# Tile rooms of the expert phase: 21 shared rooms that also hold the result, in place of 16 row slots and a separate output buffer

A Trainium2 kernel in raw Bass, reviewed for correctness before it was run.

## The reference

~~~python
import numpy as np
import jax
import jax.numpy as jnp
def _softmax(x, axis=-1):
    return jax.nn.softmax(x, axis=axis)
def _gelu(x):
    return jax.nn.gelu(x, approximate=True)
def _silu(x):
    return jax.nn.silu(x)
def _sigmoid(x):
    return jax.nn.sigmoid(x)
def _layernorm(x, axis=-1, eps=1e-05):
    m = jnp.mean(x, axis=axis, keepdims=True)
    v = jnp.var(x, axis=axis, keepdims=True)
    return (x - m) / jnp.sqrt(v + eps)
def _scatter_add(tgt, idx, src, axis=0):
    return tgt.at[idx].add(src)
def _segment_sum(src, seg, n):
    return jax.ops.segment_sum(src, seg, n)
kernel_name = 'mk_adaln_d1_jaxref_r8_cde214'
def setup_inputs(seed: int=0):
    np.random.seed(seed)
    _w = jnp.asarray
    def _L0_attn_setup():
        import math
        import jax, jax.numpy as jnp
        import numpy as np
        N_HEADS = 16
        D_EMBED = 128
        key = jax.random.key(seed)
        ks = jax.random.split(key, 5)
        b, l, d = (2, 256, D_EMBED)
        return {'x': jax.random.normal(ks[0], (b, l, d), dtype=jnp.float32), 'w_in': jax.random.normal(ks[1], (3 * d, d), dtype=jnp.float32) * 0.02, 'b_in': jax.random.normal(ks[2], (3 * d,), dtype=jnp.float32) * 0.02, 'w_out': jax.random.normal(ks[3], (d, d), dtype=jnp.float32) * 0.02, 'b_out': jax.random.normal(ks[4], (d,), dtype=jnp.float32) * 0.02}
    _L0_attn_in = _L0_attn_setup()
    def _L0_ffn_setup():
        import jax, jax.numpy as jnp
        import numpy as np
        B, S, D, E, F = (2, 256, 128, 14, 256)
        key = jax.random.key(seed)
        k = jax.random.split(key, 4)
        h = jax.random.normal(k[0], (B, S, D), dtype=jnp.float32)
        router_w = jax.random.normal(k[1], (D, E), dtype=jnp.float32) * 0.02
        w1 = jax.random.uniform(k[2], (E, D, F), dtype=jnp.float32, minval=-1.0, maxval=1.0) * float(np.sqrt(6.0 / D))
        w2 = jax.random.uniform(k[3], (E, F, D), dtype=jnp.float32, minval=-1.0, maxval=1.0) * float(np.sqrt(6.0 / F))
        b1 = jnp.zeros((E, F), dtype=jnp.float32)
        b2 = jnp.zeros((E, D), dtype=jnp.float32)
        return {'h': h, 'router_w': router_w, 'w1': w1, 'b1': b1, 'w2': w2, 'b2': b2}
    _L0_ffn_in = _L0_ffn_setup()
    _L0_c = _w((lambda *s: np.random.randn(*s).astype(np.float32) * 0.05)(32, 128))
    _L0_wmod = _w((lambda *s: np.random.randn(*s).astype(np.float32) * 0.05)(128, 6 * 128) * 128 ** (-0.5))
    _d = {'L0_attn_x': _L0_attn_in['x'], 'L0_attn_w_in': _L0_attn_in['w_in'], 'L0_attn_b_in': _L0_attn_in['b_in'], 'L0_attn_w_out': _L0_attn_in['w_out'], 'L0_attn_b_out': _L0_attn_in['b_out'], 'L0_ffn_router_w': _L0_ffn_in['router_w'], 'L0_ffn_w1': _L0_ffn_in['w1'], 'L0_ffn_b1': _L0_ffn_in['b1'], 'L0_ffn_w2': _L0_ffn_in['w2'], 'L0_ffn_b2': _L0_ffn_in['b2'], 'L0_c': _L0_c, 'L0_wmod': _L0_wmod}
    _x0 = _d['L0_attn_x']
    _d['L0_attn_x'] = jax.random.normal(jax.random.fold_in(jax.random.key(seed), 1), (32, 256, 128), dtype=_x0.dtype)
    del _x0
    return _d
def reference(L0_attn_x, L0_attn_w_in, L0_attn_b_in, L0_attn_w_out, L0_attn_b_out, L0_ffn_router_w, L0_ffn_w1, L0_ffn_b1, L0_ffn_w2, L0_ffn_b2, L0_c, L0_wmod):
    def _L0_attn_ref(x, w_in, b_in, w_out, b_out):
        import math
        import jax, jax.numpy as jnp
        import numpy as np
        N_HEADS = 16
        D_EMBED = 128
        b, l, d = x.shape
        h = N_HEADS
        scale = 1.0 / math.sqrt(d // h)
        x_proj = (x @ w_in.T + b_in).reshape(b, l, h, -1)
        q, k, v = jnp.split(x_proj, 3, axis=-1)
        att = jnp.einsum('blhd,bmhd->blmh', q, k) * scale
        att = jax.nn.softmax(att, axis=2)
        opt = jnp.einsum('blmh,blhd->blhd', att, v).reshape(b, l, d)
        return opt @ w_out.T + b_out
    def _L0_ffn_ref(h, router_w, w1, b1, w2, b2):
        import jax, jax.numpy as jnp
        import numpy as np
        B, S, D, E, F = (2, 256, 128, 14, 256)
        Bb, Ss, Dd = h.shape
        x = h.reshape(-1, Dd)
        logits = x @ router_w
        assignments = jnp.argmax(logits, axis=-1)
        probs = jax.nn.softmax(logits, axis=-1)
        weights = jnp.take_along_axis(probs, assignments[:, None], axis=1)[:, 0]
        hid = jnp.einsum('nd,edf->nef', x, w1) + b1
        hid = jax.nn.gelu(hid, approximate=False)
        all_out = jnp.einsum('nef,efd->ned', hid, w2) + b2
        sel = jnp.take_along_axis(all_out, assignments[:, None, None], axis=1)[:, 0, :]
        moe_out = (sel * weights[:, None]).reshape(Bb, Ss, Dd)
        return moe_out
    x = L0_attn_x
    mod = (_silu(L0_c) @ L0_wmod).reshape(L0_c.shape[0], 6, 1, -1)
    sa, ca, ga, sb, cb, gb = (mod[:, 0], mod[:, 1], mod[:, 2], mod[:, 3], mod[:, 4], mod[:, 5])
    ga = (2 * (ga >= 0) - 1) * jnp.maximum(jnp.abs(ga), 0.25)
    gb = (2 * (gb >= 0) - 1) * jnp.maximum(jnp.abs(gb), 0.25)
    h = _layernorm(x, axis=-1) * (1 + ca) + sa
    x = x + ga * _L0_attn_ref(h, L0_attn_w_in, L0_attn_b_in, L0_attn_w_out, L0_attn_b_out)
    h = _layernorm(x, axis=-1) * (1 + cb) + sb
    x = x + gb * _L0_ffn_ref(h, L0_ffn_router_w, L0_ffn_w1, L0_ffn_b1, L0_ffn_w2, L0_ffn_b2)
    return x
_drawn_inputs = setup_inputs
def setup_inputs(seed=0):
    import zlib
    import numpy as np
    out = dict(_drawn_inputs(seed))
    spreads = {'L0_ffn_b1': (0.0, 2.0), 'L0_ffn_b2': (0.0, 2.0)}
    factors = {'L0_attn_w_in': 4.175, 'L0_attn_b_in': 8.0, 'L0_attn_w_out': 4.152, 'L0_attn_b_out': 8.0}
    for name, (base, spread) in spreads.items():
        noise = np.random.default_rng([zlib.crc32(name.encode()), seed]).standard_normal(out[name].shape)
        drawn = base * np.exp(spread * noise) if base else spread * noise
        out[name] = jnp.asarray(drawn.astype(out[name].dtype))
    for name, factor in factors.items():
        out[name] = (out[name] * factor).astype(out[name].dtype)
    return out
~~~

## The kernel before

This version passed the check below.

Parts that the change does not touch are left out, as marked.

~~~python
from contextlib import ExitStack
import concourse.bass as bass
from concourse import mybir
from concourse.alu_op_type import AluOpType as ALU
F32 = mybir.dt.float32
BF16 = mybir.dt.bfloat16
I32 = mybir.dt.int32
ACT = mybir.ActivationFunctionType
AX_X = mybir.AxisListType.X
ds = bass.ds
P = 128
D = 128
B = 32
L = 256
LT = L // P
T = B * LT
NTOK = B * L
H = 16
DH = D // H
E = 14
F = 256
FH = F // P
SCALE = float(DH) ** -0.5
EPS = 1e-5
PAIRS = 8
RING = 3
HALF = H // 2
assert PAIRS * 4 == LT * H
Q_PART = [0, 1, 2, 0, 1, 0]
K_PART = [0, 0, 0, 1, 1, 2]
COMBOS = len(Q_PART)
ROWS = 8
ROOM = NTOK + P
PAD_AT = E * ROOM
H2, X2, GW, ID = 0, D, 2 * D, 3 * D
ROW = 3 * D + 1
OUT = D + 1
SLOTS = 16
NT = T + E - 1
TURNS = NT // SLOTS
WHOLE = T - (E - 1)
SHARED = NT - WHOLE
PACKED = T - WHOLE
SHARED_COL = 52
assert SHARED_COL >= WHOLE and SHARED_COL * 4 % 16 == 0 and SHARED_COL + SHARED <= (TURNS + 1) * SLOTS
EARLY = 12
EARLY_AT = 24
EARLY_STEP = 2
MAP_AT = EARLY_AT - 7
PRIMED = 4
FIRST = 2
LATE = 3
AT_W1, AT_W2, AT_OUT = 2, 4, 5
MAP_TURNED = 7
SHARED_AT = 12
SHARED_TURNED = SHARED_AT + 16
FIRST_SHARED = 36
FILLS_FIRST = 6
FILLS_FROM = 16
BUFS = 4
BUFS_W1 = 6
W1X = F + FH
X_LATE = 12
X_CHUNKS = [(0, 1), (1, 2), (2, 4), (4, 8)] + [(8 + 2 * n, 10 + 2 * n) for n in range(X_LATE)]
MODROWS = 4
MOD_GA, MOD_SCALE, MOD_SHIFT, MOD_GB = range(MODROWS)
BIAS_PARTS = 3
# ... lines 68 to 99 left out
class Group:
    def __init__(self, n):
        self.n = n
        self.batches = (2 * n, 2 * n + 1) if n < PAIRED else (PAIRED + n,)
        self.tiles = slice(2 * LT - LT * len(self.batches), 2 * LT)
    def at(self, b):
        first = self.tiles.start + LT * self.batches.index(b)
        return slice(first, first + LT)
def group_of(b):
    return Group(b // 2 if b < 2 * PAIRED else b - PAIRED)
PAIRED = 14
GROUPS = B - PAIRED
RING_MOD = 8
RING_ROWS = 6
RING_H = 6
def marking(b):
    return Group(b.n // 2 - 2) if b.n % 2 == 0 and 4 <= b.n < 2 * PAIRED + 2 else None
def placing(b):
    return Group(b.n // 2 - 2) if b.n % 2 == 1 and 5 <= b.n < 2 * PAIRED + 2 else None
def whole(b):
    return Group(b.n - 2 * PAIRED - 2 + PAIRED - 1) if b.n >= 2 * PAIRED + 2 else None
def leaving(b):
    late = b.n - 2 * PAIRED - 2
    return (b.n - 5,) if late < 0 else (b.n - 5 + late, b.n - 4 + late)
PADS = [(0, 6), (6, 8), (8, 10), (10, 12), (12, 14), (14, E + 1)]
def over_batches(iteration, drain):
# ... lines 126 to 130 left out
def over_tiles(step, begin, lag):
    for j in range(begin, NT + lag):
        step(j, j % SLOTS, j // SLOTS)
def visits():
    whole_ones, shared_ones = iter(range(WHOLE)), iter(range(SHARED))
    between = WHOLE - FIRST_SHARED + PACKED
    order = []
    for q in range(NT):
        k = q - FIRST_SHARED
        is_shared = k >= between or (k >= 0 and (k + 1) * PACKED // between > k * PACKED // between)
        order.append((None, next(shared_ones)) if is_shared else (next(whole_ones), None))
    return order
VISITS = visits()
AT_VISIT = [q for q, (f, v) in enumerate(VISITS) if f is not None]
def whole_of(q):
    return VISITS[q][0] if 0 <= q < NT else None
def shared_of_visit(q):
    return VISITS[q][1] if 0 <= q < NT else None
def whole_reload(q):
    f = whole_of(q)
    return min(SLOTS, WHOLE - f) if f is not None and f >= EARLY and (f - EARLY) % SLOTS == 0 else 0
def shared_reload(q):
    v = shared_of_visit(q)
    return min(SLOTS, SHARED - v) if v is not None and v % SLOTS == 0 else 0
def by_act(q):
    v = shared_of_visit(q)
    return v is not None and v % 2 == 1
def fetched(q):
    return sum(1 for k in range(q + 1) if not by_act(k)), sum(1 for k in range(q + 1) if by_act(k))
def merged_by(k):
    return min(k + E, 2 * k + 2)
def stores():
    order, packed = [], 0
    for q in range(NT):
        f, v = VISITS[q]
        if f is not None:
            order.append((f, None))
        while packed < PACKED and v is not None and merged_by(packed) == v + 1:
            order.append((None, packed))
            packed += 1
    return order
STORES = stores()
assert len(STORES) == T
def early_slots(b):
    first = EARLY_STEP * (b.n - EARLY_AT)
    return range(first, first + EARLY_STEP) if 0 <= first < EARLY else ()
def build_adaln_attention_moe(nc, x, w_qkv, b_qk, b_v, w_out, b_out, router_w, w1x, w2, b2, c_t, wmod,
                              ident, before, expert_row, first_row, tile_numbers, token_numbers, out):
    with ExitStack() as ctx:
        def sb(name, shape, dt=F32):
            return ctx.enter_context(nc.sbuf_tensor(name, shape, dt))
        def ps(name, shape, dt=F32):
            return ctx.enter_context(nc.psum_tensor(name, shape, dt))
        def sem(name):
            return ctx.enter_context(nc.semaphore(name))
        def dram(name, shape, dt=F32):
            return nc.dram_tensor(name, shape, dt, kind="Internal").ap()
        mod_rows = dram("mod_rows", (B, MODROWS * D))
        bias_dram = dram("bias_dram", (BIAS_PARTS, B * D), BF16)
        early_dram = dram("early_dram", (2, EARLY), I32)
        parts_dram = dram("parts_dram", (2, 2, 3, P, L), BF16)
        table = dram("table", (PAD_AT + ROOM, ROW))
        x_tiles = x.rearrange("b (t p) d -> p (b t) d", p=P)
        out_rows = out.rearrange("b l d -> (b l) d")
        ident_s = sb("ident_s", [P, P])
        before_s = sb("before_s", [P, P], BF16)
        before_f = sb("before_f", [P, P])
# ... lines 198 to 208 left out
        b2_s = sb("b2_s", [P, E, D])
        expert_s = sb("expert_s", [P, 3, E])
        c_s = sb("c_s", [P, B])
        silu_s = sb("silu_s", [P, 3, B])
        wmod_s = sb("wmod_s", [P, 6 * D])
        mod_s = sb("mod_s", [B, 6 * D])
        rows_out = sb("rows_out", [B, MODROWS, D])
        bias_f = sb("bias_f", [B, 2, D])
        bias_out = sb("bias_out", [B, BIAS_PARTS, D], BF16)
        bias_rows = sb("bias_rows", [BIAS_PARTS, B, D], BF16)
        mod_tmp = sb("mod_tmp", [B, 3, 2 * D])
        shift_a = sb("shift_a", [P, B])
        scale_a = sb("scale_a", [P, B])
        minus_half = sb("minus_half", [P, 2 * LT])
        eps_s = sb("eps_s", [P, 2 * LT])
        table_first = sb("table_first", [P, 6])
        pad_tile = sb("pad_tile", [P, ROW])
        x_s = sb("x_s", [P, T, D])
        out_room = sb("out_room", [P, SLOTS, D])
        q_stack = [sb(f"q_stack{p}", [P, HALF, L], BF16) for p in range(2)]
        k_stack = [sb(f"k_stack{p}", [P, HALF, L], BF16) for p in range(2)]
        bn1 = sb("bn1", [P, LT, 6])
        bn2 = sb("bn2", [P, LT, 6])
        mv = sb("mv", [P, 2, LT, 2])
        rstd = sb("rstd", [P, 2, 2 * LT])
        xhat1 = [sb(f"xhat1_{p}", [P, LT, D]) for p in range(2)]
        xhat2 = sb("xhat2", [P, LT, D])
        h_t = [sb(f"h_t{r}", [P, L]) for r in range(RING_H)]
        qk = sb("qk", [P, 2, L])
        rest = sb("rest", [P, 2, L])
        parts = sb("parts", [P, 2, 2, 3, L], BF16)
        neg_max = sb("neg_max", [P, 2, LT * H])
        exp_sum = sb("exp_sum", [P, 2, LT * H])
        inverse = sb("inverse", [P, LT * H])
        att = sb("att", [P, LT, D])
        att_t = sb("att_t", [P, L])
        mod_b = [sb(f"mod_b{r}", [P, MODROWS, D]) for r in range(RING_MOD)]
# ... lines 246 to 248 left out
        h2_t = sb("h2_t", [P, L])
        rows = [sb(f"rows{r}", [P, LT, ROW]) for r in range(RING_ROWS)]
        logit_s = sb("logit_s", [P, 2 * LT, E])
        top = sb("top", [P, 2 * LT])
# ... lines 253 to 259 left out
        place = sb("place", [P, 2, 2 * LT, E])
        place_i = [sb(f"place_i{r}", [P, 2 * LT], I32) for r in range(RING_ROWS)]
        next_row = sb("next_row", [P, E])
        token_id = sb("token_id", [P, LT], I32)
        count_f = sb("count_f", [P, 8, E])
        count_i = sb("count_i", [P, 2, E], I32)
        tile_no = sb("tile_no", [NT, 2])
        shared_no = sb("shared_no", [SHARED, 4])
# ... lines 268 to 273 left out
        map_f = sb("map_f", [NT, 4])
        rest_i = sb("rest_i", [SHARED, 4, E], I32)
        rest_f = sb("rest_f", [SHARED, 4, E])
        spans = sb("spans", [SHARED, E])
# ... lines 278 to 281 left out
        shared_p = sb("shared_p", [SHARED, 6, 2 * E])
        shared_f = sb("shared_f", [SHARED, 2, 6])
        edges = sb("edges", [SHARED, 2, SHARED], BF16)
        from_low = sb("from_low", [P, SHARED])
        mine = sb("mine", [P, SHARED], I32)
        packed = sb("packed", [P, PACKED, OUT], I32)
        first_row_of = sb("first_row_of", [NT, E])
        early_i = sb("early_i", [NT, 2, E], I32)
        early_f = sb("early_f", [NT, 5, E])
        early_k = sb("early_k", [EARLY, 2, E])
        early_col = sb("early_col", [EARLY, 4])
        early_out = sb("early_out", [EARLY, 2], I32)
        partition = sb("partition", [P, 2])
        expert_now = sb("expert_now", [1, (TURNS + 1) * SLOTS], I32)
        tile_row = sb("tile_row", [1, (TURNS + 1) * SLOTS], I32)
        end_row = sb("end_row", [1, E], I32)
        packed_now = sb("packed_now", [1, 2 * SLOTS], I32)
        rows_in = [x_room[:, s * ROW:s * ROW + ROW] for s in range(SLOTS)]
        x_t = sb("x_t", [P, BUFS, P])
        w1_ring = sb("w1_ring", [P, BUFS, W1X])
        after_rows = SLOTS * ROW
        w1_e = [w1_ring[:, k, :] for k in range(BUFS)]
        w1_e += [x_room[:, after_rows + k * W1X:after_rows + k * W1X + W1X] for k in range(BUFS_W1 - BUFS)]
        hid = sb("hid", [P, BUFS, FH, P])
        y_biased_s = sb("y_biased_s", [P, 2, D])
        y_gated_s = sb("y_gated_s", [P, 2, D])
        out_s = [out_room[:, s, :] for s in range(SLOTS)]
        scores = ps("scores", [P, RING, 1024])
        side_a = ps("side_a", [P, 512])
        side_b = ps("side_b", [P, 512])
        xhat_p = side_a[:, 0:L]
        att_p = side_a[:, 0:L]
        v_p = side_a[:, L:2 * L]
        x2_p = side_a[:, 0:L]
        h2_turn = side_b[:, 0:L]
        logit_p = side_b[:, L:L + LT * E]
        rank_p = side_b[:, L + 32:L + 32 + (2 * LT + 1) * E].rearrange("p (t e) -> p t e", e=E)
        first_qk = [scores[:, 2, 512:512 + L], scores[:, 1, 0:L]]
        hidden = [scores[:, 2, m * 512:m * 512 + F] for m in range(2)]
        expert_out = [scores[:, 0, m * 512:m * 512 + D] for m in range(2)]
        map_out = [side_a[0:1, n * NT:n * NT + WHOLE - EARLY] for n in range(2)]
        shared_out = [side_b[0:1, n * SHARED:n * SHARED + SHARED] for n in range(3)]
        edges_p = side_b[:, L:L + 2 * SHARED].rearrange("p (k v) -> p k v", k=2)
        turned = [scores[:, 1, m * 512:m * 512 + P] for m in range(2)]
        c_loaded = sem("c_loaded")
        wmod_loaded = sem("wmod_loaded")
# ... lines 328 to 421 left out
        LOADS_IN = 10
        SETS = 4
        LOADS_STACK = 2 * COMBOS
        LOADS_QK = 2
        LOADS_MOE = 3 * E // 2
        block = ctx.enter_context(nc.Block())
        def load_many(eng, row, at, n, low, high):
            return nc.values_load_multi_w_load_instructions(
                row[0:1, ds(at, n)], (eng.engine,), min_val=low, max_val=high,
# ... lines 431 to 443 left out
        def load_stacks_by(eng, p, sides):
            for side in sides:
                to, part_of = ((q_stack, Q_PART), (k_stack, K_PART))[side]
                for n, part in enumerate(part_of):
                    src = parts_dram[p, side, part].rearrange("(c g) t -> c (g t)", g=HALF)
                    eng.dma_start(to[p][n:P:ROWS, :, :].rearrange("c g t -> c (g t)"), src).then_inc(stacked[p], 16)
        @block.sync
        def _(sp):
# ... lines 452 to 471 left out
            def pad_front(n):
                first, end = PADS[n]
                sp.dma_start(table.rearrange("(e r) c -> r e c", r=ROOM)[0:P, first:end, :],
                             pad_tile[:, :].rearrange("p (o c) -> p o c", o=1).broadcast_to([P, end - first, ROW])).then_inc(pad_stored, 16)
            sp.wait_ge(pad_set, 1)
            pad_front(0)
# ... lines 478 to 487 left out
            def load_late(b):
# ... lines 489 to 491 left out
                if 0 <= k < E // 2:
                    e = slice(2 * k, 2 * k + 2)
                    if kind == 0:
                        sp.dma_start(w1x_s[:, e, :], w1x[:, e, :]).then_inc(w_moe_loaded, 16)
                        sp.dma_start(b2_s[:, e, :], b2[:, 2 * k * D:(2 * k + 2) * D].broadcast_to([P, 2 * D])).then_inc(w_moe_loaded, 16)
                    else:
                        sp.dma_start(w2_s[:, e, :, :], w2[:, e, :, :]).then_inc(w_moe_loaded, 16)
            def load_mod(b):
                r = b.slot(RING_MOD)
                sp.dma_start(mod_b[r][:, :, :], mod_rows[ds(b.n, 1), :].broadcast_to([P, MODROWS * D])).then_inc(mod_b_loaded[r], 16)
            early_rows = []
            def load_early(b):
# ... lines 504 to 506 left out
                for r in range(RING_ROWS):
                    sp.wait_ge(scattered[r], 16 * LT * len(range(r, b.n - 5, RING_ROWS)))
                sp.wait_ge(x2_ready, -(-EARLY * ROW // (LT * D)))
                for s in early_slots(b):
                    sp.dma_start(rows_in[s][:, :], table[ds(early_rows[s], P), :]).then_inc(rows_loaded[s], 16)
            def iteration(b):
                if early_slots(b):
# ... lines 514 to 547 left out
                    fill_end(e)
            ends = []
            def fill_end(e):
                sp.dma_start(table[ds(ends[e], P), :], pad_tile[:, :]).then_inc(pad_stored, 16)
            over_batches(iteration, fill_ends)
            sp.wait_ge(map_ready, 1)
            whole_rows, shared_rows = [None] * EARLY, []
            for r in range(RING_ROWS):
                sp.wait_ge(scattered[r], 16 * LT * len(range(r, B, RING_ROWS)))
            def load(j, s, turn):
                f, v = VISITS[j]
                if v == 0:
                    sp.wait_ge(map_ready, 2)
                    sp.wait_ge(pad_stored, 16 * (len(PADS) + E))
                if whole_reload(j):
                    whole_rows.extend(load_many(sp, tile_row, f, whole_reload(j), 0, PAD_AT))
                if shared_reload(j):
                    shared_rows.extend(load_many(sp, tile_row, SHARED_COL + v, shared_reload(j), 0, PAD_AT))
                if whole_of(j - SLOTS) is not None:
                    before_it = whole_of(j - SLOTS)
                    sp.wait_ge(out_stored[before_it % SLOTS], 16 * (before_it // SLOTS) + 16)
                elif j >= SLOTS:
                    sp.wait_ge(merged, shared_of_visit(j - SLOTS) + 1)
                row = whole_rows[f] if v is None else shared_rows[v]
                sp.dma_start(rows_in[s][:, :], table[ds(row, P), :]).then_inc(rows_loaded[s], 16)
                e, between = divmod(j - FILLS_FROM, 2)
                if between == 0 and 0 <= e < E - FILLS_FIRST:
                    fill_end(FILLS_FIRST + e)
            over_tiles(load, EARLY, 0)
            for s in range(SLOTS):
                sp.wait_ge(out_stored[s], 16 * len(range(s, WHOLE, SLOTS)))
            sp.wait_ge(packed_stored, 16 * PACKED)
        @block.gpsimd
        def _(pool):
            steps = Steps(pool, pool_steps, pool_held)
            pool.memset(ones_s[:, :], 1.0).then_inc(consts_set, 1)
            pool.memset(minus_half[:, :], -0.5).then_inc(consts_set, 1)
            pool.memset(eps_s[:, :], EPS).then_inc(consts_set, 1)
            pool.memset(one_hot[:, :, :], 0.0).then_inc(consts_set, 1)
            pool.memset(pad_tile[:, :], 0.0).then_inc(pad_set, 1)
            for stack in (q_stack[1], k_stack[1]):
                pool.memset(stack[:, :, :].bitcast(F32), 0.0).then_inc(stacks_set, 1)
            pool.wait_ge(consts_set, SETS)
# ... lines 591 to 606 left out
            def normalise_x2(b):
                pool.wait_ge(rstd_ready, b.n + 6)
                steps.plain()
                for t in range(LT):
                    last = pool.tensor_scalar(xhat2[:, t, :], rows[b.slot(RING_ROWS)][:, t, X2:X2 + D], mv[:, 1, t, 0:1],
                                              rstd[:, 1, LT + t:LT + t + 1], ALU.subtract, ALU.mult)
                last.then_inc(xhat2_ready, 1)
# ... lines 614 to 624 left out
            def modulate2(b):
                pool.wait_ge(xhat2_ready, b.done())
                steps.then(pool.tensor_tensor(h_scaled[:, :, :], xhat2[:, :, :], mod_row(b, MOD_SCALE), ALU.mult))
                pool.tensor_tensor(rows[b.slot(RING_ROWS)][:, :, H2:H2 + D], h_scaled[:, :, :], mod_row(b, MOD_SHIFT),
                                   ALU.add).then_inc(h2_ready, 1)
            def weigh_rows(b):
                g = group_of(b.n)
                pool.wait_ge(weighed, g.n + 1)
                r, at = b.slot(RING_ROWS), g.at(b.n)
                steps.then(pool.tensor_scalar(rows[r][:, :, ID:ROW].bitcast(I32), token_id[:, :].rearrange("p (t o) -> p t o", o=1),
                                              L * b.n + L, None, ALU.add))
                pool.tensor_tensor(rows[r][:, :, GW:GW + D], mod_row(b, MOD_GB), per_row(weight[g.n % 2][:, at]),
                                   ALU.mult).then_inc(weighted, 1)
            def scatter(b, tiles):
# ... lines 639 to 643 left out
                if b.n < B - LATE:
                    pool.wait_ge(weighted, b.done())
                else:
                    pool.wait_ge(weighted_late, b.n - (B - LATE) + 1)
                steps.plain()
                for t in tiles:
                    pool.indirect_dma_start(table, bass.IndirectOffsetOnAxis(ap=place_i[g.n % RING_ROWS][:, at.start + t:at.start + t + 1], axis=0),
                                            rows[r][:, t, :], None).then_inc(scattered[r], 16)
            root(1)
# ... lines 653 to 658 left out
            def iteration(b):
# ... lines 660 to 676 left out
                for s in early_slots(b):
                    pool.wait_ge(rows_loaded[s], 16)
                for n in leaving(b):
                    if n >= 0:
                        scatter(Batch(n), range(1) if n == B - LATE - 1 else range(LT))
            def drain():
                last = Batch(B - 1)
                attention_rows(last)
                root(B + 4)
                gate(last)
                scatter(last.ago(LATE), range(1, LT))
                scatter(last.ago(2), range(1))
                root(B + 5)
                scatter(last.ago(2), range(1, LT))
                store(0)
                scatter(last.ago(1), range(LT))
                store(1)
                scatter(last, range(LT))
            def store(n):
                q = AT_VISIT[n]
                pool.wait_ge(out_ready, q + 1)
                pool.indirect_dma_start(out_rows, bass.IndirectOffsetOnAxis(ap=rows_in[q % SLOTS][:, ID:ROW].bitcast(I32), axis=0),
                                        out_s[q % SLOTS][:, :], None).then_inc(out_stored[n % SLOTS], 16)
            def store_packed(k):
                pool.wait_ge(merged, merged_by(k))
                pool.indirect_dma_start(out_rows, bass.IndirectOffsetOnAxis(ap=packed[:, k, D:OUT], axis=0),
                                        packed[:, k, 0:D].bitcast(F32), None).then_inc(packed_stored, 16)
            over_batches(iteration, drain)
            for n, k in STORES[FIRST:]:
                if n is not None:
                    store(n)
                else:
                    store_packed(k)
        @block.scalar
        def _(act):
            act.dma_start(wmod_s[:, 0:2 * D], wmod[:, 0:2 * D]).then_inc(wmod_loaded, 16)
            act.dma_start(ident_s[:, :], ident).then_inc(w_qk_loaded, 16)
            act.wait_ge(c_loaded, 16)
            act.activation(silu_s[:, 0, :], c_s[:, :], ACT.Exp, scale=-1.0).then_inc(exp_c, 1)
            act.dma_start(b_qk_s[:, 0, :], b_qk).then_inc(b_qk_loaded, 16)
            act.dma_start(wmod_s[:, 2 * D:6 * D], wmod[:, 2 * D:6 * D]).then_inc(wmod_late_loaded, 16)
# ... lines 718 to 738 left out
            def copy_x(j):
                act.wait_ge(x_turned, j + 1)
                need(act, hid_done, j - BUFS + 1)
                act.copy(x_t[:, j % BUFS, :], turned[j % 2]).then_inc(x_t_ready, 1)
            def gelu(n):
                act.wait_ge(hid_done, n + 1)
# ... lines 745 to 749 left out
            def drain():
# ... lines 751 to 754 left out
                take_att(last)
                act.activation(table_first[:, 0:2], ident_s[:, 0:2], ACT.Gelu)
                for n in range(FIRST):
                    gelu(n)
                act.activation(table_first[:, 2:4], ident_s[:, 0:2], ACT.Exp)
                router_exp(group_of(B - 2))
                copy_x(2)
                copy_x(3)
                router_exp(group_of(B - 1))
                act.activation(table_first[:, 4:6], ident_s[:, 0:2], ACT.Gelu)
            shared_experts = []
            def fetch_shared(j):
                v = shared_of_visit(j)
                need(act, hid_ready, j - BUFS_W1 + 1)
                act.copy(w1_e[j % BUFS_W1], w1x_s[:, ds(shared_experts[v], 1), :].rearrange("p o f -> p (o f)")).then_inc(w1_copied, 1)
            def tile(j, s, turn):
                if shared_of_visit(j) == 0:
                    act.wait_ge(map_ready, 2)
                if shared_reload(j):
                    shared_experts.extend(load_many(act, expert_now, SHARED_COL + shared_of_visit(j), shared_reload(j), 0, E - 1))
                if in_range(j):
                    copy_x(j)
# ... lines 777 to 805 left out
        def _(pe):
# ... lines 807 to 856 left out
            def project_out(b):
# ... lines 858 to 861 left out
                for t in range(LT):
                    to = x2_p[:, t * P:t * P + P]
                    pe.matmul(to, ones_s[0:BIAS_PARTS, :], bias_rows[:, b.n, :], start=True, stop=False, skip_group_check=True)
                    last = pe.matmul(to, opt_t[:, t * P:t * P + P], w_gated[:, :], start=False, stop=True, skip_group_check=True)
                last.then_inc(projected, 1)
            def turn_h2(b):
                pe.wait_ge(h2_ready, b.done())
                pe.wait_ge(qk_ready, b.done(4))
                if not b.ago(-4).there():
                    need(pe, counted, b.n - PAIRED)
                for t in range(LT):
                    last = pe.transpose(h2_turn[:, t * P:t * P + P], rows[b.slot(RING_ROWS)][:, t, H2:H2 + D], ident_s[:, :])
                last.then_inc(h2_turned, 1)
            def route(b):
# ... lines 876 to 936 left out
            def load_experts(at, n):
                (whole_experts if at < WHOLE else shared_experts).extend(load_many(pe, expert_now, at, n, 0, E - 1))
            def expert_of(q):
                f, v = VISITS[q]
                return whole_experts[f] if v is None else shared_experts[v]
            def turn_map():
                pe.wait_ge(map_set, 2)
                for n, column in enumerate((0, 2)):
                    last = pe.matmul(map_out[n], map_f[0:WHOLE - EARLY, column:column + 1], ident_s[0:WHOLE - EARLY, 0:WHOLE - EARLY],
                                     start=True, stop=True)
                last.then_inc(map_turned, 1)
            def turn_shared():
                pe.wait_ge(map_set, 3)
                for n in range(3):
                    pe.matmul(shared_out[n], shared_f[:, 1, n:n + 1], ident_s[0:SHARED, 0:SHARED], start=True, stop=True)
                pe.matmul(edges_p, ones_s[0:SHARED, :], edges[:, :, :], start=True, stop=True).then_inc(map_turned, 1)
            def turn_tile(j):
                s = j % SLOTS
                pe.wait_ge(rows_loaded[s], 16 * (j // SLOTS) + 16)
                need(pe, x_t_ready, j - 1)
                pe.transpose(turned[s % 2], rows_in[s][:, H2:H2 + D], ident_s[:, :]).then_inc(x_turned, 1)
            def expand(n):
                pe.wait_ge(x_t_ready, n + 1)
                from_dve, from_act = fetched(n)
                pe.wait_ge(w1_ready, from_dve)
                need(pe, w1_copied, from_act)
                need(pe, hid_ready, n - 1)
                for f in range(FH):
                    last = pe.matmul(hidden[n % 2][:, f * P:f * P + P], w1_e[n % BUFS_W1][:, f * P:f * P + P],
                                     x_t[:, n % BUFS, :], start=True, stop=True)
                last.then_inc(hid_done, 1)
            def contract(n):
                pe.wait_ge(hid_ready, n + 1)
                need(pe, y_biased, n - 1)
                for f in range(FH):
                    last = pe.matmul(expert_out[n % 2], hid[:, n % BUFS, f, :], w2_s[:, ds(expert_of(n), 1), f, :],
                                     start=(f == 0), stop=(f == FH - 1))
                last.then_inc(y_done, 1)
            def tile(j, s, turn):
                if j == MAP_TURNED:
                    turn_map()
                if j == EARLY:
                    pe.wait_ge(map_ready, 1)
                if shared_of_visit(j) == 0:
                    pe.wait_ge(map_ready, 2)
                if whole_reload(j):
                    load_experts(whole_of(j), whole_reload(j))
                if shared_reload(j):
                    load_experts(SHARED_COL + shared_of_visit(j), shared_reload(j))
                if in_range(j):
                    turn_tile(j)
                if PRIMED <= j - AT_W1 < NT:
                    expand(j - AT_W1)
                if PRIMED < j < 2 * PRIMED:
                    contract(j - AT_W2 + 1)
                elif j > 2 * PRIMED:
                    contract(j - AT_W2)
                if j == SHARED_TURNED:
# ... lines 995 to 1039 left out
        def _(dve):
# ... lines 1041 to 1053 left out
            def x_row(b, t):
                return x_s[:, ds(LT * b.n + t, 1), :].rearrange("p t d -> p (t d)")
            def x2_row(b, t):
                return rows[b.slot(RING_ROWS)][:, t, X2:X2 + D]
# ... lines 1058 to 1123 left out
            def residual(b):
# ... lines 1125 to 1127 left out
                dve.tensor_tensor(rows[r][:, :, X2:X2 + D], x2_p.rearrange("p (t d) -> p t d", t=LT),
                                  x_s[:, ds(LT * b.n, LT), :], ALU.add).then_inc(x2_ready, 1)
            def bcast(v):
                return v.rearrange("p (t o) -> p t o", o=1).broadcast_to([P, v.shape[1], E])
# ... lines 1132 to 1199 left out
            dve.tensor_copy(ident_qk[:, :].rearrange("p (e d g) -> p e d g", e=2, d=DH),
                            ident_s[:, :].rearrange("p (e g d) -> p e d g", e=2, g=HALF)).then_inc(weights_scaled, 1)
            for n in range(2):
                dve.tensor_scalar(w_qk_s[:, n, :].rearrange("p (e d g) -> p e d g", e=2, d=DH),
# ... lines 1204 to 1481 left out
            n_all = early_f[0:SHARED, 2, E - 1:E]
            def summed_below(to, v):
                each = v.rearrange("p (o e) -> p o e", o=1).broadcast_to([SHARED, E, E])
                steps.then(dve.tensor_tensor(tiles_below[0:SHARED, :, :], below_it[0:SHARED, :, :], each, ALU.mult))
                step["shared"] = steps.did(dve.tensor_reduce(to, tiles_below[0:SHARED, :, :], AX_X, ALU.add))
            def shared_rest():
                dve.tensor_copy(bounds[:, :, 0, :], early_f[0:SHARED, 1:3, :])
# ... lines 1489 to 1543 left out
            def shared_edges():
# ... lines 1545 to 1549 left out
                steps.then(dve.tensor_scalar(shared_f[:, 1, 3:5], shared_f[:, 0, 3:5], shared_no[:, 3:4], None, ALU.add))
                for k in range(2):
                    last = dve.tensor_scalar(edges[:, k, :], ident_s[0:SHARED, 0:SHARED], shared_f[:, 1, 3 + k:4 + k], None, ALU.mult)
                last.then_inc(map_set, 1)
            def take_shared():
                dve.wait_ge(map_turned, 2)
                steps.then(dve.tensor_scalar(from_low[:, :], edges_p[:, 0, :], partition[:, 1:2], -1.0, ALU.is_le, ALU.mult))
                dve.scalar_tensor_tensor(out=mine[:, :], in0=edges_p[:, 1, :], scalar=partition[:, 1:2], in1=from_low[:, :],
                                         op0=ALU.is_gt, op1=ALU.mult)
                dve.tensor_copy(expert_now[:, SHARED_COL:SHARED_COL + SHARED], shared_out[0])
                dve.tensor_scalar(tile_row[:, SHARED_COL:SHARED_COL + SHARED], shared_out[1], float(PAD_AT), None, ALU.add)
                dve.tensor_copy(packed_now[:, 0:SHARED], shared_out[2]).then_inc(map_ready, 1)
                dve.wait_ge(map_ready, 2)
                steps.plain()
            def fetch_w1(j):
                need(dve, hid_ready, j - BUFS_W1 + 1)
                dve.tensor_copy(w1_e[j % BUFS_W1], w1x_s[:, ds(expert_of(j), 1), :].rearrange("p o f -> p (o f)")).then_inc(w1_ready, 1)
            def bias_y(n):
                k = n % SLOTS
                dve.wait_ge(y_done, n + 1)
                dve.tensor_tensor(y_biased_s[:, k % 2, :], expert_out[k % 2],
                                  b2_s[:, ds(expert_of(n), 1), :].rearrange("p o d -> p (o d)"), ALU.add).then_inc(y_biased, 1)
            def gate_y(n):
                k = n % SLOTS
                dve.wait_ge(y_biased, n + 1)
                dve.tensor_tensor(y_gated_s[:, k % 2, :], y_biased_s[:, k % 2, :], rows_in[k][:, GW:GW + D],
                                  ALU.mult).then_inc(y_gated, 1)
            def out_y(n):
                k = n % SLOTS
                dve.wait_ge(y_gated, n + 1)
                if whole_of(n) is not None:
                    dve.tensor_tensor(out_s[k][:, :], y_gated_s[:, k % 2, :], rows_in[k][:, X2:X2 + D], ALU.add).then_inc(out_ready, 1)
                else:
                    dve.tensor_tensor(rows_in[k][:, GW:GW + D], y_gated_s[:, k % 2, :], rows_in[k][:, X2:X2 + D], ALU.add).then_inc(out_ready, 1)
            def merge(n):
                k, v = n % SLOTS, shared_of_visit(n)
                dve.wait_ge(out_ready, n + 1)
                need(dve, merged, v)
                to = packed[:, ds(packed_at[v], 1), :].rearrange("p o c -> p (o c)")
                dve.scalar_tensor_tensor(out=to, in0=rows_in[k][:, GW:ROW].bitcast(I32), scalar=mine[:, v:v + 1], in1=to,
                                         op0=ALU.bitwise_and, op1=ALU.bitwise_or).then_inc(merged, 1)
            def whole_y(n):
                bias_y(n)
                gate_y(n)
                out_y(n)
            def tile(j, s, turn):
                if j == SHARED_TURNED + 2:
                    take_shared()
                if whole_reload(j + 1):
                    load_experts(whole_of(j + 1), whole_reload(j + 1))
                if shared_reload(j + 1):
                    load_experts(SHARED_COL + shared_of_visit(j + 1), shared_reload(j + 1))
                if shared_reload(j):
                    load_packed(shared_of_visit(j), shared_reload(j))
                if j == MAP_TURNED - 1:
                    take_map()
                n = j - AT_W2
                if shared_of_visit(n) == 0:
                    dve.wait_ge(pad_set, 2)
                if in_range(j + 1) and not by_act(j + 1):
                    fetch_w1(j + 1)
                if FIRST <= n <= PRIMED:
                    whole_y(n)
                elif n > PRIMED:
                    if in_range(n):
                        bias_y(n)
                    if n > PRIMED + 1:
                        out_y(n - 1)
                    if in_range(n):
                        gate_y(n)
                    if shared_of_visit(n - 2) is not None:
                        merge(n - 2)
                steps_shared = (shared_rest, shared_rest_f, shared_places, shared_places_i, shared_split, shared_split_f, shared_spans,
# ... lines 1623 to 1723 left out
def kernel(**inputs):
# ... lines 1725 to 1730 left out
    for name, a in arrays.items():
        feeds[f"in_{name}_dram"] = a
        args.append(nc.dram_tensor(f"in_{name}_dram", a.shape, mybir.dt.from_np(a.dtype), kind="ExternalInput").ap())
    args.append(nc.dram_tensor("out_0_dram", (B, L, D), F32, kind="ExternalOutput").ap())
# ... lines 1735 to 1738 left out
~~~

## The change

The expert phase gives up its separate output buffer and writes each finished tile over the gate columns of the row room it was loaded into. The space this frees holds five more rooms, so a visit uses `rows_in[j % ROOMS]` with 21 rooms and the loader can run further ahead of the stores. The sixteen `rows_loaded` and `out_stored` semaphores stay. Waits on `x_turned` in the loader and on `out_stored` in the store keep two transfers from sharing one semaphore in flight.

~~~diff
--- before.py
+++ after.py
@@ -35,8 +35,10 @@
 H2, X2, GW, ID = 0, D, 2 * D, 3 * D
 ROW = 3 * D + 1
 OUT = D + 1
 SLOTS = 16
+MORE = 5
+ROOMS = SLOTS + MORE
 NT = T + E - 1
 TURNS = NT // SLOTS
 WHOLE = T - (E - 1)
 SHARED = NT - WHOLE
@@ -223,9 +225,9 @@
         eps_s = sb("eps_s", [P, 2 * LT])
         table_first = sb("table_first", [P, 6])
         pad_tile = sb("pad_tile", [P, ROW])
         x_s = sb("x_s", [P, T, D])
-        out_room = sb("out_room", [P, SLOTS, D])
+        more_rooms = sb("more_rooms", [P, MORE, ROW])
         q_stack = [sb(f"q_stack{p}", [P, HALF, L], BF16) for p in range(2)]
         k_stack = [sb(f"k_stack{p}", [P, HALF, L], BF16) for p in range(2)]
         bn1 = sb("bn1", [P, LT, 6])
         bn2 = sb("bn2", [P, LT, 6])
@@ -296,17 +298,17 @@
         tile_row = sb("tile_row", [1, (TURNS + 1) * SLOTS], I32)
         end_row = sb("end_row", [1, E], I32)
         packed_now = sb("packed_now", [1, 2 * SLOTS], I32)
         rows_in = [x_room[:, s * ROW:s * ROW + ROW] for s in range(SLOTS)]
+        rows_in += [more_rooms[:, s, :] for s in range(MORE)]
         x_t = sb("x_t", [P, BUFS, P])
         w1_ring = sb("w1_ring", [P, BUFS, W1X])
         after_rows = SLOTS * ROW
         w1_e = [w1_ring[:, k, :] for k in range(BUFS)]
         w1_e += [x_room[:, after_rows + k * W1X:after_rows + k * W1X + W1X] for k in range(BUFS_W1 - BUFS)]
         hid = sb("hid", [P, BUFS, FH, P])
         y_biased_s = sb("y_biased_s", [P, 2, D])
         y_gated_s = sb("y_gated_s", [P, 2, D])
-        out_s = [out_room[:, s, :] for s in range(SLOTS)]
         scores = ps("scores", [P, RING, 1024])
         side_a = ps("side_a", [P, 512])
         side_b = ps("side_b", [P, 512])
         xhat_p = side_a[:, 0:L]
@@ -562,15 +564,16 @@
                 if whole_reload(j):
                     whole_rows.extend(load_many(sp, tile_row, f, whole_reload(j), 0, PAD_AT))
                 if shared_reload(j):
                     shared_rows.extend(load_many(sp, tile_row, SHARED_COL + v, shared_reload(j), 0, PAD_AT))
-                if whole_of(j - SLOTS) is not None:
-                    before_it = whole_of(j - SLOTS)
-                    sp.wait_ge(out_stored[before_it % SLOTS], 16 * (before_it // SLOTS) + 16)
-                elif j >= SLOTS:
-                    sp.wait_ge(merged, shared_of_visit(j - SLOTS) + 1)
+                if whole_of(j - ROOMS) is not None:
+                    gone = whole_of(j - ROOMS)
+                    sp.wait_ge(out_stored[gone % SLOTS], 16 * (gone // SLOTS) + 16)
+                elif j >= ROOMS:
+                    sp.wait_ge(merged, shared_of_visit(j - ROOMS) + 1)
+                need(sp, x_turned, j - SLOTS + 1)
                 row = whole_rows[f] if v is None else shared_rows[v]
-                sp.dma_start(rows_in[s][:, :], table[ds(row, P), :]).then_inc(rows_loaded[s], 16)
+                sp.dma_start(rows_in[j % ROOMS][:, :], table[ds(row, P), :]).then_inc(rows_loaded[s], 16)
                 e, between = divmod(j - FILLS_FROM, 2)
                 if between == 0 and 0 <= e < E - FILLS_FIRST:
                     fill_end(FILLS_FIRST + e)
             over_tiles(load, EARLY, 0)
@@ -694,10 +697,12 @@
                 scatter(last, range(LT))
             def store(n):
                 q = AT_VISIT[n]
                 pool.wait_ge(out_ready, q + 1)
-                pool.indirect_dma_start(out_rows, bass.IndirectOffsetOnAxis(ap=rows_in[q % SLOTS][:, ID:ROW].bitcast(I32), axis=0),
-                                        out_s[q % SLOTS][:, :], None).then_inc(out_stored[n % SLOTS], 16)
+                need(pool, out_stored[n % SLOTS], 16 * (n // SLOTS))
+                room = rows_in[q % ROOMS]
+                pool.indirect_dma_start(out_rows, bass.IndirectOffsetOnAxis(ap=room[:, ID:ROW].bitcast(I32), axis=0),
+                                        room[:, GW:GW + D], None).then_inc(out_stored[n % SLOTS], 16)
             def store_packed(k):
                 pool.wait_ge(merged, merged_by(k))
                 pool.indirect_dma_start(out_rows, bass.IndirectOffsetOnAxis(ap=packed[:, k, D:OUT], axis=0),
                                         packed[:, k, 0:D].bitcast(F32), None).then_inc(packed_stored, 16)
@@ -953,9 +958,9 @@
             def turn_tile(j):
                 s = j % SLOTS
                 pe.wait_ge(rows_loaded[s], 16 * (j // SLOTS) + 16)
                 need(pe, x_t_ready, j - 1)
-                pe.transpose(turned[s % 2], rows_in[s][:, H2:H2 + D], ident_s[:, :]).then_inc(x_turned, 1)
+                pe.transpose(turned[j % 2], rows_in[j % ROOMS][:, H2:H2 + D], ident_s[:, :]).then_inc(x_turned, 1)
             def expand(n):
                 pe.wait_ge(x_t_ready, n + 1)
                 from_dve, from_act = fetched(n)
                 pe.wait_ge(w1_ready, from_dve)
@@ -1564,30 +1569,26 @@
             def fetch_w1(j):
                 need(dve, hid_ready, j - BUFS_W1 + 1)
                 dve.tensor_copy(w1_e[j % BUFS_W1], w1x_s[:, ds(expert_of(j), 1), :].rearrange("p o f -> p (o f)")).then_inc(w1_ready, 1)
             def bias_y(n):
-                k = n % SLOTS
+                k = n % 2
                 dve.wait_ge(y_done, n + 1)
-                dve.tensor_tensor(y_biased_s[:, k % 2, :], expert_out[k % 2],
+                dve.tensor_tensor(y_biased_s[:, k, :], expert_out[k],
                                   b2_s[:, ds(expert_of(n), 1), :].rearrange("p o d -> p (o d)"), ALU.add).then_inc(y_biased, 1)
             def gate_y(n):
-                k = n % SLOTS
                 dve.wait_ge(y_biased, n + 1)
-                dve.tensor_tensor(y_gated_s[:, k % 2, :], y_biased_s[:, k % 2, :], rows_in[k][:, GW:GW + D],
+                dve.tensor_tensor(y_gated_s[:, n % 2, :], y_biased_s[:, n % 2, :], rows_in[n % ROOMS][:, GW:GW + D],
                                   ALU.mult).then_inc(y_gated, 1)
             def out_y(n):
-                k = n % SLOTS
+                room = rows_in[n % ROOMS]
                 dve.wait_ge(y_gated, n + 1)
-                if whole_of(n) is not None:
-                    dve.tensor_tensor(out_s[k][:, :], y_gated_s[:, k % 2, :], rows_in[k][:, X2:X2 + D], ALU.add).then_inc(out_ready, 1)
-                else:
-                    dve.tensor_tensor(rows_in[k][:, GW:GW + D], y_gated_s[:, k % 2, :], rows_in[k][:, X2:X2 + D], ALU.add).then_inc(out_ready, 1)
+                dve.tensor_tensor(room[:, GW:GW + D], y_gated_s[:, n % 2, :], room[:, X2:X2 + D], ALU.add).then_inc(out_ready, 1)
             def merge(n):
-                k, v = n % SLOTS, shared_of_visit(n)
+                room, v = rows_in[n % ROOMS], shared_of_visit(n)
                 dve.wait_ge(out_ready, n + 1)
                 need(dve, merged, v)
                 to = packed[:, ds(packed_at[v], 1), :].rearrange("p o c -> p (o c)")
-                dve.scalar_tensor_tensor(out=to, in0=rows_in[k][:, GW:ROW].bitcast(I32), scalar=mine[:, v:v + 1], in1=to,
+                dve.scalar_tensor_tensor(out=to, in0=room[:, GW:ROW].bitcast(I32), scalar=mine[:, v:v + 1], in1=to,
                                          op0=ALU.bitwise_and, op1=ALU.bitwise_or).then_inc(merged, 1)
             def whole_y(n):
                 bias_y(n)
                 gate_y(n)
~~~

## The check

The check is the build for the chip, then a run in the instruction-level simulator with its race detector on. The run must end, and the outputs must be finite and agree with the reference within bounds. The ways it can end:

A. it passes
B. a data race: two accesses to the same memory (SBUF, PSUM or DRAM) that nothing orders, a PSUM bank conflict among them
C. a semaphore race: a wait that different increments can meet, or an increment or clear that is not ordered with a wait and can change what the wait sees
D. deadlock or hang: instructions wait on each other for ever, whether the build finds the cycle, the simulator stops, or the run times out
E. NaN or inf turns up in an output or on the way
F. wrong values: finite, but they differ from the reference by more than the check allows
G. a read of memory that was never written or still holds another tile's data, or an access out of bounds
H. the build refuses the kernel: no space, an operand or instruction that the hardware rules do not allow, or a check of the builder such as low-precision accumulation
I. the chip stops the program with an error

## The review, before the run

The constants give NT = 77, WHOLE = 51, SHARED = 26, SLOTS = 16 and ROOMS = 21.

**Room reuse.** Load j writes room j % 21, last held by visit j-21.
- If that visit was whole, SP waits `out_stored[gone % SLOTS], 16 * (gone // SLOTS) + 16`. The store is the last reader, of both the `GW` columns and the `ID` offsets.
- If it was shared, SP waits `merged` at v+1, and `merge` is the last reader.
- For j < 21 neither branch waits. Rooms 12 to 15 are guarded by the full `scattered` waits as before, and rooms 16 to 20 are new memory in `more_rooms`.

**Result over the gate columns.** `gate_y(n)` reads `GW` and increments `y_gated`. `out_y(n)` waits `y_gated, n + 1` before writing `GW`, and its other input `X2` is disjoint. PE reads only `H2`. The store waits `out_ready, q + 1`. Shared tiles already used this layout.

**`rows_loaded`.** Sixteen semaphores now serve 21 rooms, so loads j-16 and j share one. `need(sp, x_turned, j - SLOTS + 1)` means PE has turned tile j-16, after its own wait on that semaphore. Load j therefore cannot fill that count. Pool's early waits on `rows_loaded[s]` precede its final scatters, and SP waits for every scatter before load 12.

**`out_stored`.** This deserves the least trust. Stores f and f+16 share a semaphore, while SP's wait for f has moved from load q+16 to load q+21.
- Take f = 0: SP waits for 16 at j = 21. Store 16 needs `out_ready` 17.
- DVE gives that at step 21, after `bias_y(17)`. That needs `contract(17)`, which PE issues at step 21 after `turn_tile(21)`.
- `turn_tile(21)` needs load 21, which SP issues after its wait. Five extra rooms just preserve the order.
- Later whole visits are at least 16 visits apart per semaphore, so the same chain holds. The last whole visit is at most 63, so the tail without loads does not matter.
- `need(pool, out_stored[n % SLOTS], 16 * (n // SLOTS))` also orders the stores themselves.

**Deadlock.** Load j needs the store or merge of visit j-21. `out_y(j-21)` runs at DVE step j-16 and `merge(j-21)` at step j-15, neither of which needs a load later than about j-14. Packed stores ahead in Pool's order need merges from steps no later than j-16. `x_turned` at j-15 needs only tile j-16. The fills at j = 16 to 30 are all issued before the `pad_stored` wait at the first shared visit, which is no earlier than 36. Pool's new wait is only on an earlier store of its own.

**Parity.** 16 is even, so `turned[j % 2]`, `expert_out[n % 2]` and the two-deep y buffers match the old `s % 2` and `k % 2`. `rows_loaded[s]` is still j % 16 on SP and PE alike.

**Space and shapes.** `out_room` took 16·128·4 = 8192 bytes per partition, and `more_rooms` takes 5·385·4 = 7700. Sixteen rooms plus two W1 slots use 6160 + 516 = 6676 of the 8192 floats in `x_s`, unchanged. The slice `more_rooms[:, s, :]` is two-dimensional like its siblings, and the bitcasts keep the element size. The size is not a multiple of 16 bytes, but `pad_tile` at 1540 bytes already was not, so later tensors do not newly depend on that.

**Table reads.** Whole loads may run earlier, but every scatter has finished by then, and whole tiles do not overlap the fill rows. `tile_row` columns 0 to 50 are written before `map_ready` reaches 1; `take_shared` writes only from column 52.

**Numerics.** The operations and dtypes are the same; only the destination moves.

What remains is code not shown: another use of `out_s`, or of `rows_in` modulo `SLOTS`. `need` is already called with zero or negative counts.

A 90%, B 3%, C 3%, D 1%, E 0.5%, F 1%, G 0.5%, H 1%, I 0%.

Forecast: A

## The result

The version passed the check. It also gave the right result on a Trainium2 chip.

## Which parts matter

Each of these was run through the same check:

- the change without its part at lines 957 to 957 (from `pe.transpose(turned[s % 2], rows_in[s][:, H2:H2 + D], ident_s[:, :]).t`) of the kernel before: failed with a data race ("RaceCondition: Single-core race (core 0) / READ(x_s) without proper synchronization with prior op WRITE(x_s) that updates rows_loaded5 to 32, but this READ only waited on rows_loaded5 >= 16. The prior op is SDMA packets on HWDGE queue of SP (qSPDynamicHW) engines 0,1,2,3,4,5,6,7,8,9,10,11,12,13,14,15 (#527 on engine 0). / Prior Instruction I-983 :  SP DMACopy out=[dt.float32@x_s_set:[[8192, 128], [1, 385]], R64[SP_bcreg0_lo:SP_bcreg0_hi]] in=[dt.float32@table_set:R[SP_tmp_981][[385, 128], [1, 385]], R64[SP_bcreg0_lo:SP_bcreg0_hi]] queue=qSPDynamicHW mode")

## Why

The run passed and the result on a chip was right. One run with a part left out shows that one line of the change is needed. The rest is reading.

**Rooms and semaphores count differently.** Tile j lives in room `j % ROOMS` (21), while its arrival is counted on `rows_loaded[j % SLOTS]` (16). Writer and readers must agree on both.
- The loader writes `rows_in[j % ROOMS]` and increments `rows_loaded[s]`.
- PE waits `rows_loaded[s], 16 * (j // SLOTS) + 16`, then reads `rows_in[j % ROOMS]`.
- DVE and the store use `n % ROOMS` and `q % ROOMS`.
- The early loads still use `rows_in[s]`, which is the same room because s is below 12.

**The run with a part left out.** With the old transpose line back, PE reads `rows_in[s]` and the check ends in a data race on `x_s`.
- The named write brings `rows_loaded5` to 32. Visit 5 brings that semaphore to 16 and visit 21 to 32, so the write is load 21, into room 21 % 21 = 0.
- PE at tile 16 would read `rows_in[0]`, though tile 16 was loaded into room 16. It had last waited on `rows_loaded5` at tile 5, for 16, which matches the report.
- Load 21 waits for store 0 and for `x_turned` 6. Neither orders it with a read at tile 16.
- The old line would also turn the wrong tile's rows. The race stopped that run first.

**Room release.** Load j waits for the store or merge of visit j-21. `sp.wait_ge(out_stored[gone % SLOTS], 16 * (gone // SLOTS) + 16)` takes its semaphore and count from the whole-tile number, while the room comes from the visit number. Mixing the two would wait on the wrong store once shared visits begin (not run).

**Result over the gate columns.** `gate_y(n)` is the last reader of the old `GW` values. `dve.wait_ge(y_gated, n + 1)` stands before the overwrite in `out_y`, and the store waits `out_ready, q + 1`. A whole tile's room is freed only after that store, so a separate output buffer is no longer needed.

**Two transfers on one semaphore.** `need(sp, x_turned, j - SLOTS + 1)` holds load j until tile j-16 has been turned, hence until its load landed. `need(pool, out_stored[n % SLOTS], 16 * (n // SLOTS))` holds a store until the previous one on its semaphore has landed. The Trainium skill's page "DMA: Bandwidth & Descriptors" says that early completions of a later transfer can fill an earlier one's count when both share a semaphore.

By reading, much of this order also follows from longer chains. Store f+16 needs `contract` of the visit after it, which PE issues after turning a tile whose load already waited for store f.

**Deadlock.** In `load`, SP's wait on visit j-21 stands before the DMA of tile j. The holder is the store or merge of that visit. The DVE steps behind it are j-16 and j-15, and need loads only up to about j-15.

**Not settled.** Neither added wait was left out in any run, so whether either is needed is not shown. No run of the new layout tried another number of rooms, and none gives a time.

## On a chip

This version also gave the right result on a Trainium2 chip, as stated with the result, so it was right under the chip's own timing at least once. How far the loads and stores overlap depends on DMA timing, and the Trainium skill's page "DMA: Bandwidth & Descriptors" says DMA completion is not first-in first-out per issuing engine. One right result does not prove every timing safe; the ordering waits in the code have to.

## The review in hindsight

The forecast of a pass was right. The deciding step was to follow the room number (modulo 21) and the semaphore number (modulo 16) separately, with real counts: load 21 against store 0, store 16 against `turn_tile(21)`, and load j against tile j-16. Each reuse was closed by a quoted wait, and the deadlock check was worked out in DVE steps rather than asserted.

There is one real gap. The review never states that the transpose reads `rows_in[j % ROOMS]`. It says "PE reads only `H2`" and later that "`rows_loaded[s]` is still j % 16 on SP and PE alike", which covers the columns and the semaphore but not the room. That index is the one part shown by a run to matter: with the old one, PE at tile 16 reads room 0 and nothing orders that read with load 21's write. The review raises the hazard only for code not shown, as "another use of `out_s`, or of `rows_in` modulo `SLOTS`".

It named `out_stored` as the place of least trust. Its argument holds by reading, but no run left out the waits there.

## What to carry to other kernels

When a ring of buffers grows but its semaphores do not, follow two indices for every access: which buffer it touches and which semaphore counts it. List every reader of the ring, because one reader left on the old modulus can race with a load that its waits never covered, as the run with the old transpose line showed. Where two transfers can be in flight on one semaphore, look for a wait that keeps the later from starting before the earlier has landed, since the Trainium skill says the later one's early completions can fill the count that the earlier one's wait looks for.
